# Conditioned mixture-of-experts feed-forward block with a shared expert

A Trainium2 kernel in raw Bass, and a series of changes to it. Each change is traced through the code, then its result is given.

The kernel handles T = 2048 tokens of width H = 256 (`KC` = 2) in `NG` = 4 groups of 512, of which `EARLY` = 2 keep `hid` in `arena` and the others reuse `xg` and `y_sb`; there are E = 16 experts with `I2` = 352 and a shared expert in `SJ` = 3 slices. ACT and Pool split the 64 expert weight pieces into high and low parts while PE, ACT and the vector engine form the conditioned `hid`, the router scores and the slot of every token and expert choice. A four-slot pipeline then runs `NT` = 112 expert steps: Pool gathers rows into `xg`, PE transposes and multiplies, ACT and the vector engine evacuate PSUM, and Pool scatters `y_sb` to DRAM. The shared expert's slices n = 0 to 5 run among the routing work and n = 6 to 11 after the expert steps, where the vector engine sums all parts per token. Each engine has its own program, and only counted semaphores order one engine against another.

## The inputs

The reference program's inputs, by name, type and shape:

~~~text
x: float32 [64, 32, 256]
cond_1024: float32 [64, 128]
L0_cond_W3: float32 [128, 256]
L0_cond_b3: float32 [256]
L0_cond_W2: float32 [256, 256]
L0_cond_b2: float32 [256]
L0_ffn_gate_w: float32 [16, 256]
L0_ffn_w13: float32 [16, 352, 256]
L0_ffn_w2: float32 [16, 256, 176]
L0_ffn_sw13: float32 [704, 256]
L0_ffn_sw2: float32 [256, 352]
~~~

## The kernel

This version passes the check below.

~~~python
from contextlib import ExitStack
import concourse.bass as bass
from concourse import mybir
from concourse.alu_op_type import AluOpType as ALU
P = 128
F32 = mybir.dt.float32
F32R = mybir.dt.float32r
BF16 = mybir.dt.bfloat16
F16 = mybir.dt.float16
I32 = mybir.dt.int32
U32 = mybir.dt.uint32
ACT = mybir.ActivationFunctionType
AX = mybir.AxisListType
RING = 4
LAG = 6
AHEAD = 3
def reuse(eng, sem, value):
    if not (isinstance(value, int) and value <= 0):
        eng.wait_ge(sem, value)
def adaln_moe_ffn(nc, x_rows, xT, qT, w3, b3, w2c, b2, gateT, w13T, w2T, sw13T, sw2T,
                  ident, tri, ones, iota_e, iota_h, iota_p, token1, out, top_k):
    T, H = x_rows.shape
    KC = H // P
    B = qT.shape[1]
    N = T // B
    E = gateT.shape[2]
    I2 = w13T.shape[3]
    I = I2 // 2
    IC = I // KC
    SJ = sw2T.shape[1]
    GT = 512
    NG = T // GT
    BG = GT // N
    TG = GT // P
    TT = T // P
    TK = TT * top_k
    NT = -(-(TK + E - 1) // RING) * RING
    EARLY = NG // 2
    HALF = top_k // 2
    SKIP = 1 << 15
    assert NT <= P and top_k * T < SKIP
    hid_dram = nc.dram_tensor("hid_rows", (T, H), F32, kind="Internal").ap()
    y_dram = nc.dram_tensor("expert_rows", (T * top_k, H), F32, kind="Internal").ap()
    base_dram = nc.dram_tensor("base_rows", (EARLY * GT, H), F32, kind="Internal").ap()
    late_dram = nc.dram_tensor("late_hid", (NG - EARLY, P, KC, GT), F32, kind="Internal").ap()
    with ExitStack() as ctx:
        def sb(name, shape, dt=F32):
            return ctx.enter_context(nc.sbuf_tensor(name, shape, dt))
        def sem(name):
            return ctx.enter_context(nc.semaphore(name))
        w13_hi = sb("w13_hi", [P, E, KC, I2], F32R)
        w13_lo = sb("w13_lo", [P, E, KC, I2], F32R)
        w2_hi = sb("w2_hi", [IC, E, KC, H], F32R)
        w2_lo = sb("w2_lo", [IC, E, KC, H], F32R)
        sw13 = sb("sw13", [P, KC, 2, SJ * P])
        sw2 = sb("sw2", [P, SJ, H])
        xg = sb("x_gathered", [P, RING, H])
        x_hi = sb("x_hi", [P, 2, KC * P], F32R)
        x_lo = sb("x_lo", [P, 2, KC * P], F32R)
        sil_h = sb("silu_and_h", [P, 4, I])
        sil, hid_e = sil_h[:, 0:2], sil_h[:, 2:4]
        a_hi = sb("a_hi", [IC, 2, KC * P], F32R)
        a_lo = sb("a_lo", [IC, 2, KC * P], F32R)
        y_sb = sb("y_sb", [P, RING, H])
        gidx = sb("gather_index", [P, RING], U32)
        sidx = sb("scatter_index", [P, RING], U32)
        RAWN = 4
        SEL = TK * E
        R_END = GT * KC + SEL
        LATE = (NG - EARLY) * KC * GT
        arena = sb("arena", [P, R_END + EARLY * KC * GT + TG * H + RAWN * I2])
        at = [0]
        def carve(n, start=None):
            a = at[0] if start is None else start
            at[0] = a + n
            return arena[:, a:a + n]
        x_g = [carve(KC * GT).rearrange("p (k n) -> p k n", k=KC) for _ in range(2)]
        w2c_sb = carve(KC * H).rearrange("p (k n) -> p k n", k=KC)
        assert at[0] <= R_END
        act_f = carve(2 * GT, 0).rearrange("p (b n) -> p b n", b=2)
        sel = carve(SEL)
        OH = HALF * P // 2
        OH2 = HALF * NT
        lo1 = [sel[:, b * (OH + OH2):][:, 0:OH].bitcast(F16).rearrange("p (m n) -> p m n", m=HALF) for b in range(2)]
        hi1 = [sel[:, b * (OH + OH2) + OH:][:, 0:OH2].bitcast(F16).rearrange("p (m v n) -> p m v n", m=HALF, v=2)
               for b in range(2)]
        early = [carve(KC * GT) for _ in range(EARLY)]
        rows = carve(TG * H)
        raw = carve(RAWN * I2).rearrange("p (r n) -> p r n", r=RAWN)
        hid = [h.rearrange("p (k n) -> p k n", k=KC) for h in early]
        hid += [b[:, :, :].rearrange("p r n -> p (r n)").rearrange("p (k n) -> p k n", k=KC) for b in (xg, y_sb)]
        base = [h.rearrange("p (t n) -> p t n", t=TG) for h in early]
        rows4 = rows.rearrange("p (t n) -> p t n", t=TG)
        YT = 3
        y_t = [carve(top_k * H, n * top_k * H).rearrange("p (k n) -> p k n", k=top_k) for n in range(YT)]
        hid_l = [carve(KC * GT).rearrange("p (k n) -> p k n", k=KC) for _ in range(NG - EARLY)]
        act_l = xg[:, :, :].rearrange("p r n -> p (r n)").rearrange("p (b n) -> p b n", b=2)
        def r_words(a, n):
            return rows[:, a:a + n]
        TE = TT * E
        shifted = r_words(0, TE).rearrange("p (t e) -> p t e", e=E)
        expd = r_words(TE, TE).rearrange("p (t e) -> p t e", e=E)
        score = r_words(2 * TE, TE).rearrange("p (t e) -> p t e", e=E)
        slot_te = r_words(0, TE).rearrange("p (t e) -> p t e", e=E)
        top = r_words(3 * TE, TT * 8).rearrange("p (t k) -> p t k", k=8)
        topi = r_words(3 * TE + TT * 8, TT * 8).bitcast(U32).rearrange("p (t k) -> p t k", k=8)
        w_tok = sb("w_tok", [P, TT, top_k])
        rsmall = sb("rsmall", [P, 3, TT])
        eidx = sb("eidx", [P, TK])
        slot = sb("slot", [P, TK])
        slot_i = sb("slot_i", [P, 2, TK], I32)
        slot_lo = sb("slot_lo", [P, TK])
        slot_hi = sb("slot_hi", [P, TK])
        mask = sb("mask", [P, TT + 1, E], BF16)
        esm = sb("esm", [P, 6, E])
        esi = sb("esi", [P, 2, E], I32)
        te_p = sb("te_p", [P, 1])
        te = sb("te", [1, P], I32)
        idx_f = r_words(TE, 2 * NT).rearrange("p (v n) -> p v n", v=2)
        idx_t = r_words(2 * TE, 2 * NT).rearrange("p (v n) -> p v n", v=2)
        assert 2 * NT <= TE
        g_all = sb("g_all", [P, NT], U32)
        s_all = sb("s_all", [P, NT], U32)
        ident_sb = sb("ident_sb", [P, P])
        tri_sb = sb("tri_sb", [P, P], BF16)
        ones_sb = sb("ones_sb", [P, P], BF16)
        iota_e_sb = sb("iota_e_sb", [P, E])
        iota_h_sb = sb("iota_h_sb", [P, P], F16)
        iota_p_sb = sb("iota_p_sb", [P, 1])
        token1_sb = sb("token1_sb", [P, TT])
        q_sb = sb("q_sb", [P, B])
        w3_sb = sil_h[:, 0:2].rearrange("p a n -> p (a n)")[:, 0:H]
        vsum = sil_h[:, 2:4].rearrange("p a n -> p (a n)")[:, 0:2 * KC * BG].rearrange("p (b k n) -> p b k n", b=2, k=KC)
        qemb = sb("qemb", [P, KC, B])
        b3_sb = sb("b3_sb", [P, KC])
        b2_sb = sb("b2_sb", [P, KC])
        gate_sb = sb("gate_sb", [P, KC, E])
        zeros_h = sb("zeros_h", [P, P], F16)
        odd = sil_h[:, :, :].rearrange("p a n -> p (a n)")[:, 0:2 * H].rearrange("p (b n) -> p b n", b=2)
        gu_x = ctx.enter_context(nc.psum_tensor("gu_x", [P, 4, GT], F32))
        h_y = ctx.enter_context(nc.psum_tensor("h_y", [P, 4, GT], F32))
        ps_gu, ps_x = [gu_x[:, 0], gu_x[:, 1]], [gu_x[:, 2], gu_x[:, 3]]
        ps_h, ps_y = [h_y[:, 0], h_y[:, 1]], [h_y[:, 2], h_y[:, 3]]
        ps_rank, ps_logit, ps_idx = ps_h[0], ps_h[1], ps_h[1]
        s_q = sem("q_loaded")
        s_c1 = sem("w2c_gate_loaded")
        s_c2 = sem("constants_loaded")
        s_sw = sem("shared_weights_loaded")
        s_xin = [sem(f"x_group_loaded{g}") for g in range(NG)]
        s_raw = [sem(f"raw_weights_loaded{i}") for i in range(RAWN)]
        s_whi = sem("weights_hi")
        s_wlo = sem("weights_lo")
        s_qps = sem("qemb_in_psum")
        s_qemb = sem("qemb_ready")
        s_z = sem("z_ready")
        s_cond = sem("cond_in_psum")
        s_hid = sem("hid_ready")
        s_gate = sem("logits_in_psum")
        s_tr = sem("hid_transposed")
        s_row = sem("hid_rows_ready")
        s_rowst = sem("hid_rows_stored")
        s_late = sem("late_hid_stored")
        s_v = sem("vector_step")
        s_exp = sem("exp_ready")
        s_mask = sem("mask_ready")
        s_rank = sem("ranks_in_psum")
        s_tep = sem("tile_expert_column_ready")
        s_teps = sem("tile_expert_row_in_psum")
        s_te = sem("tile_expert_ready")
        s_oh = sem("one_hots_ready")
        s_idxmm = sem("one_hots_used")
        s_idxps = sem("indices_in_psum")
        s_idx = sem("indices_ready")
        s_zero = sem("zeros_set")
        s_sgu = sem("shared_gate_up_in_psum")
        s_ssil = sem("shared_silu_ready")
        s_smul = sem("shared_act_ready")
        s_sdown = sem("shared_down_done")
        s_xt = sem("x_rows_loaded")
        s_base = sem("base_ready")
        s_basest = sem("base_stored")
        s_gi = sem("gather_index_ready")
        s_xgin = [sem(f"x_gathered{i}") for i in range(RING)]
        s_t1 = sem("x_transposed")
        s_xhi = sem("x_hi_ready")
        s_xlo = sem("x_lo_ready")
        s_gu = sem("gate_up_in_psum")
        s_sil = sem("silu_ready")
        s_h = sem("h_ready")
        s_t2 = sem("h_transposed")
        s_ahi = sem("a_hi_ready")
        s_alo = sem("a_lo_ready")
        s_yps = sem("y_in_psum")
        s_yout = sem("y_ready")
        s_scat = [sem(f"y_scattered{i}") for i in range(RING)]
        s_carry = sem("carries_a_wait")
        s_hl = sem("late_hid_loaded")
        s_yt = [sem(f"expert_rows_loaded{i}") for i in range(YT)]
        s_acc = [sem(f"sum_loaded{i}") for i in range(RING)]
        s_done = sem("token_tile_done")
        s_out = [sem(f"out_stored{i}") for i in range(RING)]
        block = ctx.enter_context(nc.Block())
        def steps(eng, body, last):
            for s in range(RING):
                body(s, s, 0)
            with eng.Fori(1, NT // RING) as q:
                for r in range(RING):
                    body(q * RING + r, r, q)
            for s in range(NT, last):
                body(s, s % RING, s // RING)
        def live(t):
            return not isinstance(t, int) or 0 <= t < NT
        PIECES = [(e, part, k) for e in range(E) for part in range(2) for k in range(KC)]
        def raw_piece(n):
            e, part, k = PIECES[n]
            r = n % RAWN
            return raw[:, r, 0:I2] if part == 0 else raw[0:IC, r, 0:H]
        def split_piece(w13, w2, n):
            e, part, k = PIECES[n]
            return w13[:, e, k] if part == 0 else w2[:, e, k]
        @block.sync
        def _(sp):
            sp.dma_start(q_sb[:, :], qT).then_inc(s_q, 16)
            sp.dma_start(w3_sb, w3).then_inc(s_q, 16)
            sp.dma_start(b3_sb[:, :], b3).then_inc(s_q, 16)
            sp.dma_start(x_g[0], xT[:, :, 0:GT]).then_inc(s_xin[0], 16)
            sp.dma_start(w2c_sb, w2c).then_inc(s_c1, 16)
            sp.dma_start(b2_sb[:, :], b2).then_inc(s_c1, 16)
            sp.dma_start(x_g[1], xT[:, :, GT:2 * GT]).then_inc(s_xin[1], 16)
            sp.dma_start(gate_sb[:, :, :], gateT).then_inc(s_c1, 16)
            for dst, src in ((ident_sb, ident), (tri_sb, tri), (ones_sb, ones), (iota_e_sb, iota_e),
                             (iota_h_sb, iota_h), (iota_p_sb, iota_p), (token1_sb, token1)):
                sp.dma_start(dst[:, :], src).then_inc(s_c2, 16)
            def load_raw(n):
                if n >= RAWN:
                    sp.wait_ge(s_wlo, n - RAWN + 1)
                e, part, k = PIECES[n]
                sp.dma_start(raw_piece(n), (w13T if part == 0 else w2T)[e, k]).then_inc(s_raw[n % RAWN], 16)
            n = 0
            while n < RAWN:
                load_raw(n)
                n += 1
            sp.dma_start(sw13[:, :, :, :], sw13T).then_inc(s_sw, 16)
            sp.dma_start(sw2[:, :, :], sw2T).then_inc(s_sw, 16)
            for g in range(NG):
                if g + 2 < NG:
                    sp.wait_ge(s_cond, g + 1)
                    sp.dma_start(x_g[g % 2], xT[:, :, (g + 2) * GT:(g + 3) * GT]).then_inc(s_xin[g + 2], 16)
                for _ in range(3 if g else 4):
                    load_raw(n)
                    n += 1
                if g >= EARLY:
                    sp.wait_ge(s_hid, (g + 1) * KC)
                    sp.dma_start(late_dram[g - EARLY], hid[g]).then_inc(s_late, 16)
                sp.wait_ge(s_row, (g + 1) * TG)
                sp.dma_start(hid_dram[g * GT:(g + 1) * GT, :].rearrange("(t p) n -> p t n", p=P),
                             rows4).then_inc(s_rowst, 16)
            for g in range(EARLY):
                while n < len(PIECES) * (g + 1) // EARLY:
                    load_raw(n)
                    n += 1
                sp.wait_ge(s_sgu, (g + 1) * SJ)
                sp.dma_start(base[g], x_rows[g * GT:(g + 1) * GT, :].rearrange("(t p) n -> p t n", p=P))\
                  .then_inc(s_xt, 16)
            for g in range(EARLY):
                sp.wait_ge(s_base, (g + 1) * 2)
                sp.dma_start(base_dram[g * GT:(g + 1) * GT, :].rearrange("(t p) n -> p t n", p=P), base[g])\
                  .then_inc(s_basest, 16)
            sp.wait_ge(s_basest, 16 * EARLY)
            sp.wait_ge(s_late, 16 * (NG - EARLY))
            sp.wait_ge(s_yout, 1)
            for g in range(NG - EARLY):
                sp.dma_start(hid_l[g], late_dram[g]).then_inc(s_hl, 16)
            for r in range(RING):
                sp.wait_ge(s_scat[r], 16 * (NT // RING))
            def load_y(t):
                sp.dma_start(y_t[t % YT], y_dram[t * P * top_k:(t + 1) * P * top_k, :]
                             .rearrange("(p k) n -> p k n", k=top_k)).then_inc(s_yt[t % YT], 16)
            def load_acc(t):
                src = base_dram if t < EARLY * TG else x_rows
                sp.dma_start(y_sb[:, t % RING], src[t * P:(t + 1) * P, :]).then_inc(s_acc[t % RING], 16)
            for t in range(YT):
                load_y(t)
                load_acc(t)
            for t in range(TT):
                if t + YT < TT:
                    if t >= 1:
                        sp.wait_ge(s_out[(t - 1) % RING], 16 * ((t - 1) // RING + 1))
                    load_acc(t + YT)
                sp.wait_ge(s_done, t + 1)
                if t + YT < TT:
                    load_y(t + YT)
                sp.dma_start(out[t * P:(t + 1) * P, :], y_sb[:, t % RING]).then_inc(s_out[t % RING], 16)
            for r in range(RING):
                sp.wait_ge(s_out[r], 16 * (TT // RING))
        @block.gpsimd
        def _(pool):
            for n in range(len(PIECES)):
                pool.wait_ge(s_whi, n + 1)
                nc.gpsimd.tensor_sub(split_piece(w13_lo, w2_lo, n), raw_piece(n),
                                     split_piece(w13_hi, w2_hi, n).bitcast(F32)).then_inc(s_wlo, 1)
            pool.wait_ge(s_rowst, 16 * NG)
            pool.wait_ge(s_late, 16 * (NG - EARLY))
            def step(s, r, q):
                if live(s):
                    pool.wait_ge(s_gi, s + 1)
                    reuse(pool, s_t1, s - (RING - 1))
                    pool.sem_inc(s_carry, 1)
                    nc.gpsimd.indirect_dma_start(
                        out=xg[:, r, :], out_offset=None, in_=hid_dram,
                        in_offset=bass.IndirectOffsetOnAxis(ap=gidx[:, r:r + 1], axis=0),
                        bounds_check=T - 1, oob_is_err=True).then_inc(s_xgin[r], 16)
                t, rt = s - LAG, (r - LAG) % RING
                if live(t):
                    pool.wait_ge(s_yout, t + 1)
                    pool.sem_inc(s_carry, 1)
                    nc.gpsimd.indirect_dma_start(
                        out=y_dram, out_offset=bass.IndirectOffsetOnAxis(ap=sidx[:, rt:rt + 1], axis=0),
                        in_=y_sb[:, rt, :], in_offset=None,
                        bounds_check=T * top_k - 1, oob_is_err=False).then_inc(s_scat[rt], 16)
            for s in range(2 * RING):
                step(s, s % RING, s // RING)
            with pool.Fori(2, NT // RING) as q:
                for r in range(RING):
                    step(q * RING + r, r, q)
            for s in range(NT, NT + LAG):
                step(s, s % RING, s // RING)
            for r in range(RING):
                pool.wait_ge(s_scat[r], 16 * (NT // RING))
        def shared_act(n):
            return (act_f if n < EARLY * SJ else act_l)[:, n % 2]
        SHIFTED = 3 * NG + 2
        @block.scalar
        def _(act):
            split = [0]
            def split_hi(count):
                for _ in range(count):
                    n = split[0]
                    if n < len(PIECES):
                        act.wait_ge(s_raw[n % RAWN], 16 * (n // RAWN + 1))
                        nc.scalar.activation(split_piece(w13_hi, w2_hi, n), raw_piece(n), ACT.Copy).then_inc(s_whi, 1)
                        split[0] += 1
            act.wait_ge(s_qps, 1)
            for k in range(KC):
                last = nc.scalar.activation(qemb[:, k], ps_h[0][:, k * B:(k + 1) * B], ACT.Relu, bias=b3_sb[:, k:k + 1])
            last.then_inc(s_qemb, 1)
            def to_rows(g):
                if g:
                    act.wait_ge(s_rowst, 16 * g)
                for i in range(TG):
                    act.wait_ge(s_tr, g * TG + i + 1)
                    nc.scalar.activation(rows4[:, i], ps_x[i % 2][:, 0:H], ACT.Copy).then_inc(s_row, 1)
            split_hi(2)
            act.wait_ge(s_c1, 16 * 3)
            for g in range(NG):
                act.wait_ge(s_cond, g + 1)
                bank = ps_gu if g % 2 == 0 else ps_y
                for m in range(KC):
                    nc.scalar.activation(hid[g][:, m], bank[m], ACT.Relu, bias=b2_sb[:, m:m + 1]).then_inc(s_hid, 1)
                split_hi(3)
                if g:
                    to_rows(g - 1)
            to_rows(NG - 1)
            def shared_silu(n):
                act.wait_ge(s_sgu, n + 1)
                reuse(act, s_sdown, n - 1)
                nc.scalar.activation(shared_act(n), gu_x[:, 2 * (n % 2)], ACT.Silu).then_inc(s_ssil, 1)
            act.wait_ge(s_v, SHIFTED)
            nc.scalar.activation(expd, shifted, ACT.Exp).then_inc(s_exp, 1)
            split_hi(4)
            for n in range(EARLY * SJ):
                shared_silu(n)
                split_hi(6)
            split_hi(len(PIECES))
            def step(s, r, q):
                if live(s):
                    act.wait_ge(s_t1, s + 1)
                    reuse(act, s_gu, s - 1)
                    nc.scalar.activation(x_hi[:, r % 2], ps_x[r % 2][:, 0:KC * P], ACT.Copy).then_inc(s_xhi, 1)
                if live(s - 1):
                    act.wait_ge(s_gu, s)
                    reuse(act, s_h, s - 2)
                    nc.scalar.activation(sil[:, (r - 1) % 2], ps_gu[(r - 1) % 2][:, 0:I], ACT.Silu).then_inc(s_sil, 1)
                if live(s - 2):
                    act.wait_ge(s_t2, s - 1)
                    reuse(act, s_yps, s - 3)
                    nc.scalar.activation(a_hi[:, r % 2], ps_h[r % 2][0:IC, 0:KC * P], ACT.Copy).then_inc(s_ahi, 1)
            steps(act, step, NT + 3)
            for n in range(EARLY * SJ, NG * SJ):
                shared_silu(n)
        @block.vector
        def _(dve):
            count = [0]
            def chain(ins):
                count[0] += 1
                ins.then_inc(s_v, 1)
                dve.wait_ge(s_v, count[0])
            nc.vector.memset(zeros_h[:, :], 0.0)
            nc.vector.memset(mask[:, TT, :], 0.0).then_inc(s_zero, 1)
            for g in range(NG):
                dve.wait_ge(s_xin[g], 16)
                x4 = x_g[g % 2].rearrange("p k (b n) -> p k b n", n=N)
                chain(nc.vector.tensor_reduce(vsum[:, g % 2], x4, AX.X, ALU.add))
                for k in range(KC):
                    last = nc.vector.scalar_tensor_tensor(
                        x4[:, k], x4[:, k], float(N), vsum[:, g % 2, k, :].unsqueeze(2).to_broadcast([P, BG, N]),
                        ALU.mult, ALU.add)
                chain(last)
                if g == 0:
                    dve.wait_ge(s_qemb, 1)
                for k in range(KC):
                    last = nc.vector.tensor_tensor(
                        x4[:, k], x4[:, k],
                        qemb[:, k, g * BG:(g + 1) * BG].unsqueeze(2).to_broadcast([P, BG, N]), ALU.mult)
                last.then_inc(s_z, 1)
                count[0] += 1
                nc.vector.sem_inc(s_v, 1)
            def per_tile(a):
                return a.unsqueeze(2).to_broadcast([P, TT, E])
            rmax, esum, rec = (rsmall[:, n, :] for n in range(3))
            lg = ps_logit[:, 0:TE].rearrange("p (t e) -> p t e", e=E)
            dve.wait_ge(s_gate, NG)
            dve.wait_ge(s_rowst, 16 * NG)
            dve.wait_ge(s_c2, 16 * 7)
            chain(nc.vector.tensor_reduce(rmax, lg, AX.X, ALU.max))
            chain(nc.vector.tensor_tensor(shifted, lg, per_tile(rmax), ALU.subtract))
            assert count[0] == SHIFTED
            dve.wait_ge(s_exp, 1)
            chain(nc.vector.tensor_reduce(esum, expd, AX.X, ALU.add))
            chain(nc.vector.reciprocal(rec, esum))
            chain(nc.vector.tensor_tensor(score, expd, per_tile(rec), ALU.mult))
            for t in range(TT):
                last = nc.vector.max(top[:, t], score[:, t])
            chain(last)
            for t in range(TT):
                last = nc.vector.max_index(topi[:, t], top[:, t], score[:, t])
            chain(last)
            chain(nc.vector.tensor_copy(eidx[:, :].rearrange("p (t k) -> p t k", k=top_k), topi[:, :, 0:top_k]))
            sel_v = sel.rearrange("p (j e) -> p j e", e=E)
            chain(nc.vector.tensor_tensor(sel_v, eidx[:, :].unsqueeze(2).to_broadcast([P, TK, E]),
                                          iota_e_sb[:, :].unsqueeze(1).to_broadcast([P, TK, E]), ALU.is_equal))
            sel4 = sel.rearrange("p (t k e) -> p t k e", k=top_k, e=E)
            with nc.allow_low_precision("a mask of zeros and ones"):
                nc.vector.tensor_reduce(mask[:, 0:TT, :], sel.rearrange("p (t k e) -> p t e k", k=top_k, e=E),
                                        AX.X, ALU.add).then_inc(s_mask, 1)
            chain(nc.vector.tensor_reduce(esum, top[:, :, 0:top_k], AX.X, ALU.add))
            chain(nc.vector.tensor_scalar_add(rmax, esum, 1e-20))
            chain(nc.vector.reciprocal(rec, rmax))
            chain(nc.vector.tensor_tensor(w_tok[:, :, :], top[:, :, 0:top_k],
                                          rec.unsqueeze(2).to_broadcast([P, TT, top_k]), ALU.mult))
            def shared_mul(n):
                dve.wait_ge(s_ssil, n + 1)
                a = shared_act(n)
                nc.vector.tensor_tensor(a, a, gu_x[:, 2 * (n % 2) + 1], ALU.mult).then_inc(s_smul, 1)
            def base_add(g):
                dve.wait_ge(s_xt, 16 * (g + 1))
                dve.wait_ge(s_sdown, (g + 1) * SJ)
                for b in range(2):
                    v = base[g][:, 2 * b:2 * b + 2, :].rearrange("p t n -> p (t n)")
                    nc.vector.tensor_tensor(v, v, ps_y[b], ALU.add).then_inc(s_base, 1)
            shared_mul(0)
            tiles, ends, begin, zero, le = (esm[:, n, :] for n in range(5))
            dve.wait_ge(s_rank, 1)
            chain(nc.vector.tensor_scalar(esi[:, 0, :], ps_rank[:, TE:TE + E], float(P - 1), None, ALU.add))
            chain(nc.vector.tensor_scalar(esi[:, 1, :], esi[:, 0, :], 7, None, ALU.arith_shift_right))
            nc.vector.memset(zero, 0.0)
            chain(nc.vector.tensor_copy(tiles, esi[:, 1, :]))
            chain(nc.vector.tensor_tensor_scan(ends, tiles, zero, 0.0, ALU.add, ALU.add))
            chain(nc.vector.tensor_tensor(begin, ends, tiles, ALU.subtract))
            chain(nc.vector.tensor_scalar(begin, begin, float(P), None, ALU.mult))
            chain(nc.vector.tensor_tensor(slot_te, ps_rank[:, 0:TE].rearrange("p (t e) -> p t e", e=E),
                                          begin.unsqueeze(1).to_broadcast([P, TT, E]), ALU.add))
            chain(nc.vector.tensor_scalar(le, ends, iota_p_sb[:, 0:1], None, ALU.is_le))
            chain(nc.vector.tensor_reduce(te_p[:, :], le, AX.X, ALU.add))
            nc.vector.tensor_scalar_min(te_p[:, :], te_p[:, :], float(E - 1)).then_inc(s_tep, 1)
            for k in range(top_k):
                last = nc.vector.tensor_tensor(sel4[:, :, k], sel4[:, :, k], slot_te, ALU.mult)
            chain(last)
            chain(nc.vector.tensor_reduce(slot[:, :], sel_v, AX.X, ALU.add))
            chain(nc.vector.tensor_copy(slot_i[:, 0, :], slot[:, :]))
            chain(nc.vector.tensor_scalar(slot_i[:, 1, :], slot_i[:, 0, :], P - 1, None, ALU.bitwise_and))
            chain(nc.vector.tensor_copy(slot_lo[:, :], slot_i[:, 1, :]))
            chain(nc.vector.tensor_scalar(slot_i[:, 1, :], slot_i[:, 0, :], 7, None, ALU.arith_shift_right))
            chain(nc.vector.tensor_copy(slot_hi[:, :], slot_i[:, 1, :]))
            chain(nc.vector.memset(hi1[0][:, 0, 1, :], 0.0))
            dve.wait_ge(s_teps, 1)
            nc.vector.tensor_copy(te[:, :], ps_rank[0:1, 0:P]).then_inc(s_te, 1)
            shared_mul(1)
            def one_hots(t):
                for half in range(2):
                    reuse(dve, s_idxmm, 2 * t + half - 1)
                    for m in range(HALF):
                        k = half * HALF + m
                        j = t * top_k + k
                        col = slice(j, j + 1) if isinstance(t, int) else bass.ds(j, 1)
                        tok = slice(t, t + 1) if isinstance(t, int) else bass.ds(t, 1)
                        last = nc.vector.tensor_scalar(hi1[half][:, m, 0, :], iota_h_sb[:, 0:NT], slot_hi[:, col],
                                                       token1_sb[:, tok], ALU.is_equal, ALU.mult)
                        if k:
                            last = nc.vector.tensor_scalar(hi1[half][:, m, 1, :], iota_h_sb[:, 0:NT], slot_hi[:, col],
                                                           float(k), ALU.is_equal, ALU.mult)
                        last = nc.vector.tensor_scalar(lo1[half][:, m, :], iota_h_sb[:, :], slot_lo[:, col],
                                                       None, ALU.is_equal)
                    last.then_inc(s_oh, 1)
            one_hots(0)
            with dve.Fori(1, TG) as t:
                one_hots(t)
            shared_mul(2)
            for g in range(1, NG):
                with dve.Fori(g * TG, (g + 1) * TG) as t:
                    one_hots(t)
                if g + 2 < EARLY * SJ:
                    shared_mul(g + 2)
                if g == 1:
                    base_add(0)
            dve.wait_ge(s_idxps, 1)
            chain(nc.vector.tensor_copy(idx_f[:, :, :], ps_idx[:, 0:2 * NT].rearrange("p (v n) -> p v n", v=2)))
            nc.vector.tensor_scalar(g_all[:, :], idx_f[:, 0, :], -1.0, 0.0, ALU.add, ALU.max)
            chain(nc.vector.tensor_scalar(idx_t[:, 0, :], idx_f[:, 0, :], 0.0, float(SKIP), ALU.is_equal, ALU.mult))
            chain(nc.vector.scalar_tensor_tensor(idx_t[:, 1, :], idx_f[:, 0, :], float(top_k), idx_f[:, 1, :],
                                                 ALU.mult, ALU.add))
            chain(nc.vector.scalar_tensor_tensor(idx_f[:, 1, :], idx_t[:, 1, :], float(-top_k), idx_t[:, 0, :],
                                                 ALU.add, ALU.add))
            chain(nc.vector.tensor_copy(s_all[:, :], idx_f[:, 1, :]))
            def gather_index(s, r, q):
                reuse(dve, s_xgin[r], q * 16)
                col = slice(s, s + 1) if isinstance(s, int) else bass.ds(s, 1)
                nc.vector.tensor_copy(gidx[:, r:r + 1], g_all[:, col]).then_inc(s_gi, 1)
            dve.wait_ge(s_late, 16 * (NG - EARLY))
            for s in range(AHEAD):
                gather_index(s, s, 0)
            for n in range(NG + 2, EARLY * SJ):
                shared_mul(n)
            for g in range(1, EARLY):
                base_add(g)
            def step(s, r, q):
                if isinstance(s, int):
                    if s + AHEAD < NT:
                        gather_index(s + AHEAD, (s + AHEAD) % RING, (s + AHEAD) // RING)
                else:
                    gather_index(s + AHEAD, (r + AHEAD) % RING, q + (r + AHEAD) // RING)
                if live(s):
                    dve.wait_ge(s_xhi, s + 1)
                    nc.vector.tensor_tensor(x_lo[:, r % 2], ps_x[r % 2][:, 0:KC * P], x_hi[:, r % 2].bitcast(F32),
                                            ALU.subtract).then_inc(s_xlo, 1)
                if live(s - 1):
                    b = (r - 1) % 2
                    dve.wait_ge(s_sil, s)
                    reuse(dve, s_t2, s - 2)
                    nc.vector.tensor_tensor(hid_e[:, b], sil[:, b], ps_gu[b][:, I:I2], ALU.mult).then_inc(s_h, 1)
                if live(s - 2):
                    dve.wait_ge(s_ahi, s - 1)
                    nc.vector.tensor_tensor(a_lo[:, r % 2], ps_h[r % 2][0:IC, 0:KC * P], a_hi[:, r % 2].bitcast(F32),
                                            ALU.subtract).then_inc(s_alo, 1)
                if live(s - 3):
                    rt = (r - 3) % RING
                    reuse(dve, s_scat[rt], 16 * (q + (r - 3) // RING))
                    t = s - 3
                    col = slice(t, t + 1) if isinstance(t, int) else bass.ds(t, 1)
                    nc.vector.tensor_copy(sidx[:, rt:rt + 1], s_all[:, col])
                    dve.wait_ge(s_yps, t + 1)
                    nc.vector.tensor_copy(y_sb[:, rt], ps_y[rt % 2][:, 0:H]).then_inc(s_yout, 1)
            for s in range(2 * RING):
                step(s, s % RING, s // RING)
            with dve.Fori(2, NT // RING - 1) as q:
                for r in range(RING):
                    step(q * RING + r, r, q)
            for s in range(NT - RING, NT + 3):
                step(s, s % RING, s // RING)
            n = EARLY * SJ
            seq = [0]
            for t in range(TT):
                if n < NG * SJ:
                    shared_mul(n)
                    n += 1
                acc, part = y_sb[:, t % RING], odd[:, t % 2]
                y = y_t[t % YT]
                dve.wait_ge(s_yt[t % YT], 16 * (t // YT + 1))
                dve.wait_ge(s_acc[t % RING], 16 * (t // RING + 1))
                late = t >= EARLY * TG
                if late:
                    dve.wait_ge(s_sdown, (t // TG + 1) * SJ)
                    i = t - EARLY * TG
                for k in range(top_k):
                    if k >= 2:
                        dve.wait_ge(s_v, count[0] - 1)
                    if k == 1:
                        if late:
                            ins = nc.vector.scalar_tensor_tensor(
                                part, y[:, k], w_tok[:, t, k:k + 1],
                                h_y[:, i // 2, (i % 2) * H:(i % 2 + 1) * H], ALU.mult, ALU.add)
                        else:
                            ins = nc.vector.tensor_scalar(part, y[:, k], w_tok[:, t, k:k + 1], None, ALU.mult)
                    else:
                        dst = part if k % 2 else acc
                        ins = nc.vector.scalar_tensor_tensor(dst, y[:, k], w_tok[:, t, k:k + 1], dst, ALU.mult, ALU.add)
                    ins.then_inc(s_v, 1)
                    count[0] += 1
                dve.wait_ge(s_v, count[0])
                nc.vector.tensor_tensor(acc, acc, part, ALU.add).then_inc(s_done, 1)
        @block.tensor
        def _(pe):
            pe.wait_ge(s_q, 16 * 3)
            for k in range(KC):
                last = nc.tensor.matmul(ps_h[0][:, k * B:(k + 1) * B], w3_sb[:, k * P:(k + 1) * P], q_sb[:, :],
                                        start=True, stop=True)
            last.then_inc(s_qps, 1)
            pe.wait_ge(s_c1, 16 * 3)
            pe.wait_ge(s_c2, 16 * 7)
            def transpose(dst, src):
                return nc.tensor.matmul(dst, src, ident_sb[:, :], is_transpose=True, start=True, stop=True)
            def logits_and_rows(g):
                pe.wait_ge(s_hid, (g + 1) * KC)
                for i in range(TG):
                    c = (g * TG + i) * E
                    for k in range(KC):
                        last = nc.tensor.matmul(ps_logit[:, c:c + E], hid[g][:, k, i * P:(i + 1) * P], gate_sb[:, k],
                                                start=(k == 0), stop=(k == KC - 1))
                last.then_inc(s_gate, 1)
                for i in range(TG):
                    reuse(pe, s_row, g * TG + i - 1)
                    for k in range(KC):
                        last = transpose(ps_x[i % 2][:, k * P:(k + 1) * P], hid[g][:, k, i * P:(i + 1) * P])
                    last.then_inc(s_tr, 1)
            for g in range(NG):
                pe.wait_ge(s_z, g + 1)
                reuse(pe, s_hid, (g - 1) * KC)
                bank = ps_gu if g % 2 == 0 else ps_y
                for m in range(KC):
                    for k in range(KC):
                        last = nc.tensor.matmul(bank[m], w2c_sb[:, k, m * P:(m + 1) * P], x_g[g % 2][:, k],
                                                start=(k == 0), stop=(k == KC - 1))
                last.then_inc(s_cond, 1)
                if g:
                    logits_and_rows(g - 1)
            logits_and_rows(NG - 1)
            def shared_gu(n):
                g, j = n // SJ, n % SJ
                h = hid[g] if g < EARLY else hid_l[g - EARLY]
                if n == 0:
                    pe.wait_ge(s_sw, 32)
                    pe.wait_ge(s_row, NG * TG)
                reuse(pe, s_smul, n - 1)
                for v in range(2):
                    for k in range(KC):
                        last = nc.tensor.matmul(gu_x[:, 2 * (n % 2) + v], sw13[:, k, v, j * P:(j + 1) * P], h[:, k],
                                                start=(k == 0), stop=(k == KC - 1))
                last.then_inc(s_sgu, 1)
            def shared_down(n):
                g, j = n // SJ, n % SJ
                pe.wait_ge(s_smul, n + 1)
                if g and g < EARLY:
                    pe.wait_ge(s_base, 2 * g)
                for i in range(TG):
                    bank = h_y[:, (2 if g < EARLY else 2 * (g - EARLY)) + i // 2]
                    last = nc.tensor.matmul(bank[:, (i % 2) * H:(i % 2 + 1) * H],
                                            shared_act(n)[:, i * P:(i + 1) * P], sw2[:, j],
                                            start=(j == 0 and i % 2 == 0), stop=(j == SJ - 1), skip_group_check=True)
                last.then_inc(s_sdown, 1)
            def place(t):
                for half in range(2):
                    pe.wait_ge(s_oh, 2 * t + (half + 1))
                    for m in range(HALF):
                        last = nc.tensor.matmul(ps_idx[:, 0:2 * NT], lo1[half][:, m], hi1[half][:, m],
                                                start=False, stop=False, skip_group_check=True)
                    last.then_inc(s_idxmm, 1)
            def zero_pass(start):
                return nc.tensor.matmul(ps_idx[:, 0:2 * NT], zeros_h[:, :], iota_h_sb[:, 0:1].to_broadcast([P, 2 * NT]),
                                        start=start, stop=not start, skip_group_check=True)
            shared_gu(0)
            pe.wait_ge(s_mask, 1)
            pe.wait_ge(s_zero, 1)
            nc.tensor.matmul(ps_rank[:, 0:TE + E], tri_sb[:, :], mask[:, :, :], start=True, stop=False)
            for t in range(TT):
                n = TT - t
                last = nc.tensor.matmul(ps_rank[:, (t + 1) * E:TE + E], ones_sb[:, :],
                                        mask[:, t, :].unsqueeze(1).to_broadcast([P, n, E]),
                                        start=False, stop=(t == TT - 1))
            last.then_inc(s_rank, 1)
            shared_gu(1)
            shared_down(0)
            pe.wait_ge(s_tep, 1)
            nc.tensor.matmul(ps_rank[0:1, 0:P], te_p[:, :], ident_sb[:, :], start=True, stop=True).then_inc(s_teps, 1)
            zero_pass(True)
            place(0)
            with pe.Fori(1, TG) as t:
                place(t)
            shared_gu(2)
            shared_down(1)
            for g in range(1, NG):
                with pe.Fori(g * TG, (g + 1) * TG) as t:
                    place(t)
                if g + 2 < EARLY * SJ:
                    shared_gu(g + 2)
                    shared_down(g + 1)
            zero_pass(False).then_inc(s_idxps, 1)
            for n in range(NG + 2, EARLY * SJ):
                shared_gu(n)
                shared_down(n - 1)
            shared_down(EARLY * SJ - 1)
            pe.wait_ge(s_te, 1)
            pe.wait_ge(s_wlo, len(PIECES))
            pe.wait_ge(s_base, 2 * EARLY)
            pe.wait_ge(s_smul, EARLY * SJ)
            def step(s, r, q):
                if live(s):
                    pe.wait_ge(s_xgin[r], 16 * q + 16)
                    reuse(pe, s_xlo, s - 1)
                    for k in range(KC):
                        last = transpose(ps_x[r % 2][:, k * P:(k + 1) * P], xg[:, r, k * P:(k + 1) * P])
                    last.then_inc(s_t1, 1)
                if live(s - 1):
                    t, b = s - 1, (r - 1) % 2
                    e = expert(t)
                    pe.wait_ge(s_xlo, s)
                    reuse(pe, s_h, s - 2)
                    n = 0
                    for k in range(KC):
                        for a, w in ((x_hi, w13_hi), (x_hi, w13_lo), (x_lo, w13_hi)):
                            last = nc.tensor.matmul(ps_gu[b][:, 0:I2], a[:, b, k * P:(k + 1) * P], w[:, bass.ds(e, 1), k],
                                                    start=(n == 0), stop=(n == 3 * KC - 1))
                            n += 1
                    last.then_inc(s_gu, 1)
                if live(s - 2):
                    b = r % 2
                    pe.wait_ge(s_h, s - 1)
                    reuse(pe, s_alo, s - 3)
                    for k in range(KC):
                        last = transpose(ps_h[b][0:IC, k * P:(k + 1) * P], hid_e[:, b, k * IC:(k + 1) * IC])
                    last.then_inc(s_t2, 1)
                if live(s - 3):
                    b = (r - 3) % 2
                    e = expert(s - 3)
                    pe.wait_ge(s_alo, s - 2)
                    reuse(pe, s_yout, s - 4)
                    n = 0
                    for k in range(KC):
                        for a, w in ((a_hi, w2_hi), (a_hi, w2_lo), (a_lo, w2_hi)):
                            last = nc.tensor.matmul(ps_y[b][:, 0:H], a[:, b, k * P:(k + 1) * P], w[:, bass.ds(e, 1), k],
                                                    start=(n == 0), stop=(n == 3 * KC - 1))
                            n += 1
                    last.then_inc(s_yps, 1)
            def expert(t):
                col = slice(t, t + 1) if isinstance(t, int) else bass.ds(t, 1)
                return pe.value_load(te[0:1, col], min_val=0, max_val=E - 1)
            steps(pe, step, NT + 3)
            pe.wait_ge(s_hl, 16 * (NG - EARLY))
            pe.wait_ge(s_yout, NT)
            for n in range(EARLY * SJ, NG * SJ):
                shared_gu(n)
                if n > EARLY * SJ:
                    shared_down(n - 1)
            shared_down(NG * SJ - 1)
_OUT = "out_0_dram"
def kernel(**inputs):
    import numpy as np
    import concourse.bacc as bacc
    import ml_dtypes
    from concourse.bass_utils import run_bass_kernel_spmd
    a = {k: np.asarray(v) for k, v in inputs.items()}
    x = a["x"]
    B, N, H = x.shape
    T, KC = B * N, H // P
    w13, w2, sw13, sw2 = (a["L0_ffn_" + n] for n in ("w13", "w2", "sw13", "sw2"))
    E, I2 = w13.shape[:2]
    I = I2 // 2
    IS = sw13.shape[0] // 2
    SJ = -(-IS // P)
    TT = T // P
    def chunks(m):
        return m.reshape(KC, P, -1).transpose(1, 0, 2)
    sg = np.zeros((KC, P, 2, SJ * P), np.float32)
    sg[..., :IS] = sw13.reshape(2, IS, KC, P).transpose(2, 3, 0, 1)
    sd = np.zeros((SJ * P, H), np.float32)
    sd[:IS] = sw2.T
    ar = np.arange
    ins = {
        "x_rows": x.reshape(T, H),
        "xT": chunks(x.reshape(T, H).T),
        "qT": a["cond_1024"].T,
        "w3": a["L0_cond_W3"],
        "b3": a["L0_cond_b3"].reshape(KC, P).T,
        "w2c": chunks(a["L0_cond_W2"]),
        "b2": a["L0_cond_b2"].reshape(KC, P).T,
        "gateT": chunks(a["L0_ffn_gate_w"].T),
        "w13T": w13.transpose(0, 2, 1).reshape(E, KC, P, I2),
        "w2T": w2.transpose(0, 2, 1).reshape(E, KC, I // KC, H),
        "sw13T": sg.transpose(1, 0, 2, 3),
        "sw2T": sd.reshape(SJ, P, H).transpose(1, 0, 2),
        "ident": np.eye(P, dtype=np.float32),
        "tri": np.triu(np.ones((P, P), np.float32), 1).astype(ml_dtypes.bfloat16),
        "ones": np.ones((P, P), ml_dtypes.bfloat16),
        "iota_e": np.tile(ar(E, dtype=np.float32), (P, 1)),
        "iota_h": np.tile(ar(P).astype(np.float16), (P, 1)),
        "iota_p": ar(P, dtype=np.float32)[:, None],
        "token1": (ar(P)[:, None] + P * ar(TT)[None, :] + 1).astype(np.float32),
    }
    ins = {k: np.ascontiguousarray(v) for k, v in ins.items()}
    nc = bacc.Bacc("TRN2", target_bir_lowering=False, num_devices=1, dynamic_dma_scratch_size=8192)
    aps = {k: nc.dram_tensor(k, v.shape, mybir.dt.from_np(v.dtype), kind="ExternalInput").ap() for k, v in ins.items()}
    aps["out"] = nc.dram_tensor(_OUT, (T, H), F32, kind="ExternalOutput").ap()
    adaln_moe_ffn(nc, top_k=6, **aps)
    r = run_bass_kernel_spmd(nc, [ins], core_ids=[0])
    return r.results[0][_OUT].reshape(B, N, H)
~~~

## The check

Each version is built for the chip and then run in the instruction-level simulator with its race detector on. The run must end, and the outputs must be finite and agree with the reference within bounds. A version can fail by a data race (a PSUM bank conflict among them), a semaphore race, a deadlock, NaN or inf, wrong values, a read of memory that it has not written, or a refusal by the build. The simulator fills memory that was never written with NaN and refuses most reads of bytes that still belong to an earlier tile.

## Change 1, to the kernel above

~~~diff
--- before.py
+++ after.py
@@ -268,7 +268,7 @@
                   .then_inc(s_basest, 16)
             sp.wait_ge(s_basest, 16 * EARLY)
             sp.wait_ge(s_late, 16 * (NG - EARLY))
-            sp.wait_ge(s_yout, 1)
+            sp.wait_ge(s_yout, LAG + 1)
             for g in range(NG - EARLY):
                 sp.dma_start(hid_l[g], late_dram[g]).then_inc(s_hl, 16)
             for r in range(RING):
@@ -304,7 +304,6 @@
             def step(s, r, q):
                 if live(s):
                     pool.wait_ge(s_gi, s + 1)
-                    reuse(pool, s_t1, s - (RING - 1))
                     pool.sem_inc(s_carry, 1)
                     nc.gpsimd.indirect_dma_start(
                         out=xg[:, r, :], out_offset=None, in_=hid_dram,
~~~

The change drops Pool's `s_t1` wait before each gather into `xg` and raises SP's wait before loading `hid_l` from `s_yout` 1 to `LAG + 1`. Two things are to be checked: whether `s_gi` at `s + 1` implies that the transposes of tile `s - RING` have finished reading `xg[:, r]`, and whether `s_yout` can reach `LAG + 1` without later work from SP.

Gather `s` overwrites `xg[:, r]`, last read by the transposes of tile `s - 4`; the dropped line asked `s_t1` for `s - 3`. The increment that lifts `s_gi` to `s + 1` is in `gather_index(s)`, which the vector engine reaches at the head of its `step(s - 3)`. Ahead of it stands `step(s - 4)`, whose `s_xhi` wait has the value `s - 3`. ACT raises `s_xhi` for that tile only after its own `s_t1` wait, also `s - 3`. So `s_gi` carries the dropped condition, and tiles 0 to 3 never had one.

`LAG + 1` is 7, out of 112 increments of `s_yout`. The seventh copies tile 6 in the vector engine's `step(9)`, after `s_scat[2]` at 16, the scatter of tile 2. Pool issues that in its `step(8)`, after `s_gi` 9 and `s_yout` 3, both from the vector engine's `step(5)`. What SP issues behind the raised wait signals `s_hl`, `s_yt` and `s_acc`, which PE and the vector engine await only after their expert steps, and `s_out`, which SP alone awaits. The weight loads and the `x_rows` loads into `base` stand in front of it, so the count reaches 7.

Verdict: it passes the check.

Result: the version passed the check.

## Change 2, to the kernel above

~~~diff
--- before.py
+++ after.py
@@ -620,7 +620,8 @@
                 for i in range(TG):
                     reuse(pe, s_row, g * TG + i - 1)
                     for k in range(KC):
-                        last = transpose(ps_x[i % 2][:, k * P:(k + 1) * P], hid[g][:, k, i * P:(i + 1) * P])
+                        last = nc.tensor.transpose(ps_x[i % 2][:, k * P:(k + 1) * P], hid[g][:, k, i * P:(i + 1) * P],
+                                                   ident_sb[:, :])
                     last.then_inc(s_tr, 1)
             for g in range(NG):
                 pe.wait_ge(s_z, g + 1)
@@ -694,7 +695,7 @@
                     shared_gu(g + 2)
                     shared_down(g + 1)
             zero_pass(False).then_inc(s_idxps, 1)
-            for n in range(NG + 2, EARLY * SJ):
+            for n in range(TG + 1, EARLY * SJ):
                 shared_gu(n)
                 shared_down(n - 1)
             shared_down(EARLY * SJ - 1)
@@ -707,7 +708,8 @@
                     pe.wait_ge(s_xgin[r], 16 * q + 16)
                     reuse(pe, s_xlo, s - 1)
                     for k in range(KC):
-                        last = transpose(ps_x[r % 2][:, k * P:(k + 1) * P], xg[:, r, k * P:(k + 1) * P])
+                        last = nc.tensor.transpose(ps_x[r % 2][:, k * P:(k + 1) * P], xg[:, r, k * P:(k + 1) * P],
+                                                   ident_sb[:, :])
                     last.then_inc(s_t1, 1)
                 if live(s - 1):
                     t, b = s - 1, (r - 1) % 2
@@ -726,7 +728,8 @@
                     pe.wait_ge(s_h, s - 1)
                     reuse(pe, s_alo, s - 3)
                     for k in range(KC):
-                        last = transpose(ps_h[b][0:IC, k * P:(k + 1) * P], hid_e[:, b, k * IC:(k + 1) * IC])
+                        last = nc.tensor.transpose(ps_h[b][0:IC, k * P:(k + 1) * P], hid_e[:, b, k * IC:(k + 1) * IC],
+                                                   ident_sb[:, :])
                     last.then_inc(s_t2, 1)
                 if live(s - 3):
                     b = (r - 3) % 2
~~~

The change writes the three `transpose` uses as `nc.tensor.transpose` with `ident_sb`, and starts PE's trailing shared-expert loop at `TG + 1` instead of `NG + 2`. Two things are to be checked: whether `nc.tensor.transpose` issues the same operation and returns an instruction that can carry the increment, and whether PE still runs `shared_gu` and `shared_down` exactly once for each `n`.

The helper passed `dst, src, ident_sb[:, :]` to a matmul in transpose mode; `nc.tensor.transpose` takes output, input and identity in that order, and `last` still carries the increment. That place holds.

`EARLY * SJ` is 6. PE calls `shared_gu(0)`, `shared_gu(1)` and `shared_gu(2)`, and the loop over `g` = 1, 2, 3 adds n = 3, 4, 5, each with `shared_down(n - 1)`. The old trailing range 6 to 6 was empty; 5 to 6 runs `shared_gu(5)` and `shared_down(4)` again. The repeat writes `gu_x[:, 2]` and `gu_x[:, 3]` after `reuse(pe, s_smul, n - 1)`, here 4, a count passed when the first `shared_down(4)` saw 5. ACT's `shared_silu(5)` reads `gu_x[:, 2]` once `s_sgu` is 6 and `s_sdown` is 4, both from PE work before the repeat. Neither side waits for the other on that bank, and the Trainium skill's PSUM page says that the chip does not arbitrate such accesses. The second `shared_down(4)` would also add its slice twice, but PE issues it later.

Verdict: it fails with a data race.

Result: the version failed with a data race.

~~~text
PsumBankConflict: PSUM bank conflict (core 0): Activation READ(gu_x) and the earlier PE WRITE(gu_x) both use PSUM bank 2, partitions 0-31, and nothing orders them: the earlier instruction is PE instruction #244 and engine Activation is only synchronized with PE instructions through #237. Two engines may not access one 2048-byte PSUM bank within the same 32-partition quadrant at the same time, reads included and whether or not their bytes overlap (here partitions 0-127 on PE and 0-127 on Activation): the bank is one single-ported RAM per partition and the hardware does not arbitrate. On trn2 the NEFF runs to completion and NRT reports TRAINIUM_NC_ERROR_TYPE_PSUM_COLLISION (NRT_EXEC_COMPLETED_WITH_ERR, code 1004), a colliding read can return corrupted data and a colliding Activation or DVE write is mostly dropped; measured for every pairing of a PE write, an Activation read or write and a DVE read or write in one block, clean across quadrants and across banks. Order the two with a semaphore wait, or put them on different banks. (neuron-cc's scheduler fences such pairs, in a pass concourse does not run; Tile serializes the accesses to each PSUM bank.)
[cut]
~~~

## Change 3, to the kernel above

~~~diff
--- before.py
+++ after.py
@@ -529,7 +529,7 @@
             dve.wait_ge(s_late, 16 * (NG - EARLY))
             for s in range(AHEAD):
                 gather_index(s, s, 0)
-            for n in range(NG + 2, EARLY * SJ):
+            for n in range(TG + 1, EARLY * SJ):
                 shared_mul(n)
             for g in range(1, EARLY):
                 base_add(g)
~~~

The change starts the vector engine's trailing `shared_mul` loop at `TG + 1` instead of `NG + 2`. Two things are to be checked: whether each `shared_act(n)` is multiplied exactly once across the earlier calls and this loop, and whether the count of `s_smul` still agrees with the waits in `shared_gu` and `shared_down`.

The vector engine calls `shared_mul(0)`, `shared_mul(1)` and `shared_mul(2)`, and the loop over `g` = 1, 2, 3 calls n = 3, 4, 5, since `EARLY * SJ` is 6. The old trailing range 6 to 6 was empty; 5 to 6 multiplies `shared_act(5)`, the slot `act_f[:, 1]` of `arena`, a second time. The repeat waits only for `s_ssil` 6, already reached.

PE reads that slot in `shared_down(5)`, released by `s_smul` 6 from the first product and by `s_base` 2. It issues those matmuls right after `zero_pass(False).then_inc(s_idxps, 1)`. The vector engine's latest order against PE is `dve.wait_ge(s_idxps, 1)`, which covers `zero_pass` and nothing behind it. No wait on `s_sdown` 6 precedes the repeat, so its write to `act_f[:, 1]` and PE's read of it are unordered.

The count breaks too: `s_smul` reaches 7 early, so `shared_down(6)` would pass its wait without product 6. That comes after the expert steps, so the race on `arena` is met first.

Verdict: it fails with a data race.

Result: the version failed with a data race.

~~~text
RaceCondition: Single-core race (core 0)
WRITE(arena) without proper synchronization with prior op READ(arena) which is PE instruction #243, but this WRITE is only synchronized with PE instructions through #242.
Prior Instruction I-2225 :  PE Matmult wait:S[base_ready]>=2 out=[dt.float32@h_y_set+1024:[[2048, 128], [1, 256]]] in=[dt.float32@sw2_set+512:[[768, 128], [1, 256]], dt.float32@arena_set+512:[[7040, 128], [1, 128]]] start_tensor_calc=False stop_tensor_calc=True tile_size=(128, 128) tile_position=(0, 0) 
Current Instruction I-1427 : DVE TensorTensor wait:S[shared_silu_ready]>=6 out=[dt.float32@arena_set+512:[[7040, 128], [1, 512]]] in=[dt.float32@arena_set+512:[[7040, 128], [1, 512]], dt.float32@gu_x_set+1536:[[2048, 128], [1, 512]]] op=AluOpType.mult  update:S[shared_act_ready]++1
~~~
